# A change to a kernel

A Trainium2 kernel in raw Bass. Each change is traced through the code before it is run; then its result is given, and at the end why.

## The inputs

From the reference program:

~~~python
kernel_name = 'mk_sandwich_d1_jaxref_r8_f89b91'
~~~

The reference program's inputs, by name, type and shape:

~~~text
L0_attn_x: float32 [16, 512, 128]
L0_attn_Wq: float32 [128, 128]
L0_attn_Wk: float32 [128, 128]
L0_attn_Wv: float32 [128, 128]
L0_attn_Wo: float32 [128, 128]
L0_ffn_wqkv: float32 [2, 128, 1536]
L0_ffn_q_scale: float32 [2, 64]
L0_ffn_k_scale: float32 [2, 64]
L0_ffn_wo: float32 [2, 512, 128]
L0_ffn_ln_g: float32 [2, 128]
L0_ffn_ln_b: float32 [2, 128]
L0_ffn_w1: float32 [2, 128, 682]
L0_ffn_b1: float32 [2, 682]
L0_ffn_w2: float32 [2, 341, 128]
L0_ffn_b2: float32 [2, 128]
~~~

## The kernel

This version passes the check below. Parts that the changes do not touch are left out, as marked.

~~~python
from contextlib import ExitStack
import numpy as np
import concourse.bass as bass
from concourse import mybir
B, T, D = 16, 512, 128
P = 128
NT = T // P
STREAMS = 2
ROUNDS = B // STREAMS
LA_HEADS, LA_DH = 16, 8
GROUPS, SLOTS = 4, 4
DEPTH, HEADS, DH, WIN = 2, 8, 64, 64
INNER = HEADS * DH
# ... lines 14 to 20 left out
VW = DH + 1
# ... lines 22 to 28 left out
def _constants():
# ... lines 30 to 54 left out
    q, k = np.arange(WIN)[:, None], np.arange(WIN)[None, :]
    own, before = np.where(k <= q, 0, MASKED), np.where(k >= q, 0, MASKED)
    later = np.concatenate([np.concatenate([own, before], 1), np.concatenate([before, own], 1)], 0)
    first = later.copy()
    first[:WIN, WIN:] = MASKED
    put("mask_first", np.tile(first, (1, 4)))
    put("mask_later", np.tile(later, (1, 4)))
    idx = np.arange(0, DH, 2, dtype=f)
    inv = (f(1.0) / f(10000.0) ** (idx / f(DH))).astype(f)
    t = np.arange(T, dtype=f)
    ang = (t[:, None] * inv[None, :]).astype(f)
    base = ((idx + f(0.4 * DH)) / f(1.4 * DH)).astype(f)
    scale = (base[None, :] ** ((t - T // 2) / f(WIN // 2))[:, None]).astype(f)
    c, s = np.cos(ang), np.sin(ang)
    put("q_cos", rows(np.concatenate([c * scale, c * scale], 1)))
    put("q_sin", rows(np.concatenate([-s * scale, s * scale], 1)))
    put("k_cos", rows(np.concatenate([c / scale, c / scale], 1)))
    put("k_sin", rows(np.concatenate([-s / scale, s / scale], 1)))
    return np.concatenate(parts, 1)
CONSTANTS = _constants()
NCONST = CONST_COLS["mask_first"][0]
NSETUP = CONSTANTS.shape[1] - NCONST
class Step:
    def __init__(self, kind, s, l=0, j=0, n=0):
        self.kind, self.s, self.l, self.j, self.n = kind, s, l, j, n
    def moved(self, by):
        return Step(self.kind, self.s, self.l, self.j, self.n + by)
SPAN = {"qkv_tile": 4.2, "yt": 0.53, "awo": 1.5, "h": 1.5, "sh": 4, "h2t": 1.5, "w1": 7.2, "w2": 3.5, "ln_in": 1.18,
        "norm_in": 2, "ln_attn": 1.5, "norm_attn": 1.5, "ln_mid": 2.55, "norm_mid": 1.4, "ln_ffn": 3,
        "norm_ffn": 1.4, "ln_out": 4.2, "norm_out": 1.4}
LAG = {"phi": 0.85, "at": 1.67, "as": 2.79, "ao": 3.3, "qkt": 1.7, "pt": 1.56, "o": 2.34, "ot": 3.09, "wo": 4.27}
ROUND = 282
PHASES = [{"before": (9.0, 16.9), "linear": (20.7, 54.4), "after": (27.2, 62.6), "qkv0": (62.7, 89.9),
           "attn0": (87.2, 142.4), "ffn0": (142.4, 187.9), "qkv1": (182.8, 229.0), "attn1": (224.7, 262.0),
           "ffn1": (266.2, 281.3)},
          {"before": (93.5, 98.8), "linear": (98.8, 148.9), "after": (145.4, 146.3), "qkv0": (148, 176.9),
           "attn0": (176.8, 214.1), "ffn0": (214.1, 229), "qkv1": (229, 281.8), "attn1": (269.5, 327.7),
           "ffn1": (335.9, 363.9)}]
# ... lines 93 to 98 stand in the diff
def one_by_one(s, l, kinds):
    out, at = [], 0.0
    for kind in kinds:
        out.append((at, Step(kind, s, l)))
        at += SPAN[kind]
    return out, at
def pipelined(s, l, kinds, count):
    out = [(j + LAG.get(kind, 0), Step(kind, s, l, j)) for kind in kinds for j in range(count)]
    return out, count + LAG.get(kinds[-1], 0)
def phase(s, name):
    if name == "before":
        return one_by_one(s, 0, ("ln_in", "norm_in", "yt"))
    if name == "linear":
        return pipelined(s, 0, ("aqkv", "phi", "at", "as", "ao"), NT)
    if name == "after":
        return one_by_one(s, 0, ("awo", "ln_attn", "norm_attn", "ln_mid", "norm_mid"))
    l = int(name[-1])
    if name.startswith("qkv"):
        before, t0 = one_by_one(s, l, ("h",))
        tiles, t1 = pipelined(s, l, ("qkv", "qkt"), NT)
        per_tile = SPAN["qkv_tile"]
        return before + [(t0 + t * per_tile, x) for t, x in tiles], t0 + (t1 + 0.5) * per_tile
    if name.startswith("attn"):
        out, _ = pipelined(s, l, ("s", "pt", "o"), UNITS)
        for kind in ("ot", "wo"):
            out += [(2 * j + 1 + LAG[kind], Step(kind, s, l, j)) for j in range(NT)]
        return out, UNITS + LAG["wo"]
    kinds = ("sh", "ln_ffn", "norm_ffn", "h2t", "w1", "w2") + (("ln_out", "norm_out") if l == DEPTH - 1 else ())
    return one_by_one(s, l, kinds)
def window(engine):
    placed = []
    for s in range(STREAMS):
        at = latest = -1.0
        for name, (start, end) in PHASES[s].items():
            steps, whole = phase(s, name)
            if name.startswith("attn"):
                at = latest = -1.0
            for t, step in sorted(steps, key=lambda x: (x[0], -x[1].j)):
# ... lines 137 to 145 left out
def banks_of(steps, count):
    free, banks = [0.0] * BANKS, {}
    for turn in range(2):
        for time, step in steps:
# ... lines 150 to 156 left out
LN_ORDER = {"ln_in": 0, "ln_attn": 1, "ln_mid": 2, "ln_ffn": 3, "ln_out": 5}
LN_ORDER.update({k.replace("ln_", "norm_"): n for k, n in LN_ORDER.items()})
def order_of(step):
    if step.kind in LN_ORDER:
        return LN_ORDER[step.kind] + (step.l if step.kind.endswith("_ffn") else 0)
    return step.l * tiles_of(step.kind) + step.j
def tiles_of(kind):
    if kind in ("s", "pt", "o"):
        return UNITS
    if kind in ("qkv", "qkt", "ot", "wo", "aqkv", "phi", "at", "as", "ao"):
        return NT
    return 1
def steps_of(kind):
    if kind in LN_ORDER:
        return 6
    return tiles_of(kind) * (DEPTH if kind in ("h", "qkv", "qkt", "s", "pt", "o", "ot", "wo", "sh", "h2t", "w1", "w2") else 1)
class Signal:
    def __init__(self, nc, ctx, name, kind, incs=1, per_inc=1, steps=None):
        self.steps = steps_of(kind) if steps is None else steps
        self.incs, self.per_inc = incs, per_inc
        self.sems = [ctx.enter_context(nc.semaphore(f"{name}_{s}")) for s in range(STREAMS)]
    def start(self):
        return self.steps * self.incs * self.per_inc
    def of(self, step):
        return self.sems[step.s]
    def at(self, i, step, k=None, back=0, order=None):
        k = self.incs if k is None else k
        order = order_of(step) if order is None else order
        fixed = (((step.n + 1) * self.steps + order - back) * self.incs + k) * self.per_inc
        return self.sems[step.s], i.times(self.start()) + fixed
class Round:
    def __init__(self, eng, i):
        self.eng, self.i, self.kept = eng, i, {}
    def times(self, by):
        if isinstance(self.i, int):
            return self.i * by
        if by not in self.kept:
            self.kept[by] = self.eng.snap(self.i * by)
        return self.kept[by]
def build(nc, x, wq, wk, wv, wo_la, wqkv, q_scale, k_scale, wo, ln_g, ln_b, w1, b1, w2, b2, consts, out):
# ... lines 197 to 200 left out
    with ctx:
# ... lines 202 to 213 left out
        wqkv_sb = sb("wqkv_sb", [P, DEPTH, 2, 3 * INNER], f16)
        wo_sb = sb("wo_sb", [P, DEPTH, PAIRS, D])
        w1_sb = sb("w1_sb", [P, DEPTH, 2, 2 * HID], f16)
        w2_sb = sb("w2_sb", [P, DEPTH, 3, D])
        b2_rows = sb("b2_rows", [P, DEPTH, D])
        b1_cols = sb("b1_cols", [P, DEPTH, 2, 3])
        ln_cols = sb("ln_cols", [P, DEPTH, 2])
        rope = sb("rope", [P, DEPTH, 4, NT * DH])
# ... lines 222 to 226 left out
        v_rows = [sb(f"v_rows{s}", [P, NT, HEADS, VW]) for s in range(STREAMS)]
        v_even = [sb(f"v_even{s}", [P, NT, HEADS, VW]) for s in range(STREAMS)]
# ... lines 229 to 257 left out
        o_rows = sb("o_rows", [P, INNER])
        o_cols = sb("o_cols", [P, INNER])
        h2_rows = sb("h2_rows", [P, NT, D])
        h2_whole = h2_rows[:, :, :].rearrange("p j d -> p (j d)")
        h2_cols = sb("h2_cols", [P, 2, T], f16)
        hidden = sb("hidden", [P, 3, T])
        def k_windows(of, ahead, first):
            ap = of[..., first:first + WIN]
            return bass.AP(tensor=ap.tensor, offset=ap.offset, ap=[*ap.ap[:-1], [ODD + ahead, 2], list(ap.ap[-1])])
        def turned_keys(copy, st, b, half):
            rows = slice(half * DH, (half + 1) * DH)
            return copy(k_windows(k_cols[st.s][rows, :, half, :], WIN, st.j * WIN),
                        bank[b[0]][rows, :].rearrange("p (c e n) -> p c e n", c=PAIRS, e=2))
        bank = [ctx.enter_context(nc.psum_tensor(f"bank{b}", [P, 512], f32)) for b in range(BANKS)]
        def signal(name, kind, incs=1, per_inc=1, steps=None):
            return Signal(nc, ctx, name, kind, incs, per_inc, steps)
        pe_yt = signal("pe_yt", "yt")
        pe_aqkv = signal("pe_aqkv", "aqkv")
        pe_at = signal("pe_at", "at")
        pe_as = signal("pe_as", "as", GROUPS)
        pe_ao = signal("pe_ao", "ao")
        pe_awo = signal("pe_awo", "awo")
        pe_h = signal("pe_h", "h")
        pe_qkv = signal("pe_qkv", "qkv", 3)
        pe_qkt = signal("pe_qkt", "qkt", 2)
        pe_s = signal("pe_s", "s")
        pe_pt = signal("pe_pt", "pt")
        pe_o = signal("pe_o", "o")
        pe_ot = signal("pe_ot", "ot")
        pe_wo = signal("pe_wo", "wo")
        pe_sh = signal("pe_sh", "sh")
        pe_h2t = signal("pe_h2t", "h2t")
        pe_w1 = signal("pe_w1", "w1", 6)
        pe_w2 = signal("pe_w2", "w2")
        act_yt = signal("act_yt", "yt")
        act_av = signal("act_av", "aqkv")
        act_slots = signal("act_slots", "as")
# ... lines 295 to 301 stand in the diff
        act_pt = signal("act_pt", "pt")
        act_ot = signal("act_ot", "ot")
        act_h2x = signal("act_h2x", "sh")
        act_h2t = signal("act_h2t", "h2t", 2)
        act_gelu = signal("act_gelu", "w1", 3)
        dve_ln = signal("dve_ln", "ln_in", 4 + 4 + 1 + 4)
        dve_arope = signal("dve_arope", "aqkv", 2)
        dve_aphi = signal("dve_aphi", "aqkv", 2)
        dve_sm = signal("dve_sm", "as", GROUPS)
        dve_ao = signal("dve_ao", "ao", 3)
        dve_state = signal("dve_state", "ao", 2, steps=NT - 1)
        dve_xmid = signal("dve_xmid", "ln_attn", steps=1)
        dve_rope = signal("dve_rope", "qkv", 4)
        dve_k_rotated = signal("dve_k_rotated", "qkv")
        dve_ss = signal("dve_ss", "qkv", 2)
        dve_k = signal("dve_k", "qkt")
        dve_max = signal("dve_max", "s", 2)
        dve_on = signal("dve_on", "o", 2)
        dve_h = signal("dve_h", "h", 2)
        dve_h2t = signal("dve_h2t", "h2t")
        dve_wo = signal("dve_wo", "wo")
        dve_h2 = signal("dve_h2", "sh")
        dve_u = signal("dve_u", "w1", 3)
        dve_w2 = signal("dve_w2", "w2")
        dve_out = signal("dve_out", "ln_out", steps=1)
        pool_rstd = signal("pool_rstd", "ln_in")
        pool_qexp = signal("pool_qexp", "at")
        pool_ar = signal("pool_ar", "aqkv")
# ... lines 330 to 342 stand in the diff
            "w2": [(dve_w2, 1)],
        }
        banks_by_name = banks_of(window("tensor"), {kind: len(of) for kind, of in RELEASED.items()})
        def plan(steps, users):
            taken, users = [], dict(users)
            for step in steps:
                mine = []
                for b, readers in zip(banks_by_name[name_of(step)], RELEASED.get(step.kind, [])):
                    mine.append((b, users.get(b, [])))
                    last = Step("norm_attn", step.s, n=step.n) if step.kind == "awo" else step
                    users[b] = [(sig, k, last) for sig, k in zip(readers[::2], readers[1::2])]
                taken.append(mine)
            return taken, users
        def one_round_on(users):
            return {b: [(sig, k, st.moved(-1)) for sig, k, st in u] for b, u in users.items()}
        def rounds_of(engine):
            body = [x for _, x in window(engine)]
            return ([x for x in body if x.n == 0],
                    body,
                    [x for x in body if x.n < 0])
        first_steps, body_steps, last_steps = rounds_of("tensor")
        first_plan, first_users = plan(first_steps, {})
        _, body_users = plan(body_steps, {})
        before = {b: one_round_on(body_users).get(b, []) + one_round_on(first_users).get(b, []) for b in range(BANKS)}
        body_plan, _ = plan(body_steps, before)
        last_plan, _ = plan(last_steps, before)
        def whole_program(eng, engine, run):
            first, body, last = rounds_of(engine)
            run(Round(eng, 0), first)
            with eng.Fori(1, ROUNDS) as i:
                run(Round(eng, i), body)
            run(Round(eng, ROUNDS), last)
        setup_const = room[:, 4 * D:4 * D + NSETUP]
        whole_wqkv = [q_cols[l][:, :, :].rearrange("p c n -> p (c n)")[:, 0:3 * INNER] for l in range(DEPTH)]
        whole_w1 = [room[:, 4 * D + NSETUP + l * 2 * HID:4 * D + NSETUP + (l + 1) * 2 * HID] for l in range(DEPTH)]
        qk_scale = room[:, 4 * D + NSETUP + DEPTH * 2 * HID:4 * D + NSETUP + DEPTH * 2 * (HID + DH)].rearrange(
            "p (l w c) -> p l w c", l=DEPTH, w=2)
# ... lines 380 to 382 left out
        LOADS = 2 + 4 + DEPTH * (1 + 1 + 1 + 1 + 1 + 1 + 6 + 2 + 2)
        with nc.Block() as block:
            @block.sync
            def _(sp):
                sp.dma_start(const[:, :], consts[:, 0:NCONST]).then_inc(loaded, 16)
                sp.dma_start(setup_const, consts[:, NCONST:NCONST + NSETUP]).then_inc(loaded, 16)
                for n, w in enumerate((wq, wk, wv, wo_la)):
                    sp.dma_start(room[:, n * D:(n + 1) * D], w).then_inc(loaded, 16)
                for l in range(DEPTH):
                    sp.dma_start(whole_wqkv[l], wqkv[l]).then_inc(loaded, 16)
                    sp.dma_start(wo_sb[:, l, :, :], wo[l].rearrange("(c p) n -> p c n", p=P)).then_inc(loaded, 16)
                    sp.dma_start(whole_w1[l], w1[l]).then_inc(loaded, 16)
                    sp.dma_start(w2_sb[:, l, 0:2, :], w2[l, 0:256, :].rearrange("(c p) n -> p c n", p=P)).then_inc(loaded, 16)
                    sp.dma_start(w2_sb[0:HID - 256, l, 2, :], w2[l, 256:HID, :]).then_inc(loaded, 16)
                    sp.dma_start(b2_rows[:, l, :], b2[l:l + 1, :].to_broadcast([P, D])).then_inc(loaded, 16)
                    for half in range(2):
                        for c, (at, n) in enumerate(HID_CHUNKS):
                            sp.dma_start(b1_cols[0:n, l, half, c:c + 1],
                                         b1[l, half * HID + at:half * HID + at + n].unsqueeze(1)).then_inc(loaded, 16)
                    sp.dma_start(ln_cols[:, l, 0:1], ln_g[l].unsqueeze(1)).then_inc(loaded, 16)
                    sp.dma_start(ln_cols[:, l, 1:2], ln_b[l].unsqueeze(1)).then_inc(loaded, 16)
                    sp.dma_start(qk_scale[:, l, 0, :], q_scale[l:l + 1, :].to_broadcast([P, DH])).then_inc(loaded, 16)
                    sp.dma_start(qk_scale[:, l, 1, :], k_scale[l:l + 1, :].to_broadcast([P, DH])).then_inc(loaded, 16)
                for sig in every:
                    for sem in sig.sems:
                        sp.sem_inc(sem, sig.start())
            @block.gpsimd
            def _(pool):
                for s in range(STREAMS):
                    pool.memset(k_cols[s][:, :, :, :], 0.0)
                    pool.memset(v_rows[s][:, :, :, :], 1.0)
# ... lines 414 to 423 left out
            def _(act):
                act.wait_ge(loaded, 16 * LOADS)
                for l in range(DEPTH):
# ... lines 427 to 429 left out
            def _(dve):
                dve.wait_ge(loaded, 16 * LOADS)
                for l in range(DEPTH):
                    for c, (_, n) in enumerate(HID_CHUNKS):
                        of = b1_cols[0:n, l, 0, c:c + 1]
                        dve.tensor_scalar(of, of, W_SCALE, None, ALU.mult)
                    for n, (whole, halves) in enumerate(((whole_wqkv[l], wqkv_sb[:, l, :, :]),
                                                         (whole_w1[l], w1_sb[:, l, :, :]))):
                        dve.wait_ge(halved, 2 * l + n + 1)
                        dve.scalar_tensor_tensor(out=halves[:, 1, :], in0=whole, scalar=W_SCALE, in1=halves[:, 0, :],
                                                 op0=ALU.mult, op1=ALU.subtract)
                dve.tensor_copy(ident_h[:, :], ident)
                dve.tensor_copy(mask_h[:, 0, :], cst("mask_first"))
                dve.tensor_copy(mask_h[:, 1, :], cst("mask_later"))
                for l in range(DEPTH):
                    for w, (names, by) in enumerate(((("q_cos", "q_sin"), QK_SCALE), (("k_cos", "k_sin"), 1.0))):
                        sc = qk_scale[:, l, w, :].rearrange("p (a b) -> p a b", a=2)
                        for c, name in enumerate(names):
                            scales = sc[:, ::-1, :] if c else sc
                            for j in range(NT):
                                dve.scalar_tensor_tensor(
                                    out=rope[:, l, 2 * w + c, j * DH:(j + 1) * DH].rearrange("p (a b) -> p a b", a=2),
                                    in0=cst(name)[:, j * DH:(j + 1) * DH].rearrange("p (a b) -> p a b", a=2),
                                    scalar=by, in1=scales, op0=ALU.mult, op1=ALU.mult)
                for s in range(STREAMS):
                    dve.memset(v_even[s][:, 1:NT, :, :], 1.0)
                    dve.memset(v_even[s][0:WIN, 0, :, :], 1.0)
                    dve.memset(v_even[s][WIN:P, 0, :, :], 0.0)
                dve.wait_ge(turned, 1)
                dve.tensor_copy(w_la[:, :], bank[0][:, 0:3 * D])
                dve.tensor_copy(wo_la_t[:, :], bank[0][:, 3 * D:4 * D])
        with nc.Block() as block:
            @block.sync
            def _(sp):
                def load(i, s, n):
                    st = Step("ln_in", s, n=n)
                    sp.wait_ge(*out_stored.at(i, st, back=1, order=0))
                    sp.dma_start(x_io[s][:, :, :], x[bass.ds(i.i * STREAMS + n * STREAMS + s, 1), :, :].rearrange(
                        "o (j p) d -> p (o j) d", p=P)).then_inc(x_loaded.of(st), 16)
                def store(i, s, n):
                    st = Step("ln_out", s, n=n)
# ... lines 471 to 488 stand in the diff
            def _(pe):
                def take(i, banks, use):
                    b, users = banks[use]
                    for sig, k, st in users:
                        pe.wait_ge(*sig.at(i, st, k, order=0 if sig.steps == 1 else None))
                    return bank[b]
                def yt(i, st, banks):
                    to = take(i, banks, 0)
                    pe.wait_ge(*dve_ln.at(i, Step("ln_in", st.s, n=st.n)))
                    for j in range(NT):
                        mm = pe.transpose(to[:, j * P:(j + 1) * P], y_rows[:, j, :], ident)
                    mm.then_inc(pe_yt.of(st), 1)
                def aqkv(i, st, banks):
                    to = take(i, banks, 0)
                    pe.wait_ge(*act_yt.at(i, Step("yt", st.s, n=st.n)))
                    pe.matmul(to[:, 0:3 * D], y_cols[:, st.j * P:(st.j + 1) * P], w_la[:, :],
                              start=True, stop=True).then_inc(pe_aqkv.of(st), 1)
                def at(i, st, banks):
                    to = take(i, banks, 0)
                    pe.wait_ge(*dve_aphi.at(i, Step("aqkv", st.s, 0, st.j, st.n)))
                    for w in range(2):
                        mm = pe.transpose(to[:, w * P:(w + 1) * P], la_phi[:, st.j, w * D:(w + 1) * D], ident)
                    mm.then_inc(pe_at.of(st), 1)
                def scores_linear(i, st, banks):
                    a = st.j % 2
                    pe.wait_ge(*pool_qexp.at(i, Step("at", st.s, 0, st.j, st.n)))
                    for g in range(GROUPS):
                        to = take(i, banks, g)
                        rows = slice(32 * g, 32 * g + 32)
                        pe.matmul(to[:, :], la_qk_cols[rows, a, P:2 * P],
                                  la_qexp[rows, a, :, :].rearrange("p s q -> p (s q)"),
                                  start=True, stop=True).then_inc(pe_as.of(st), 1)
                def out_linear(i, st, banks):
                    j, a = st.j, st.j % 2
                    to = take(i, banks, 0)
                    pe.wait_ge(*act_av.at(i, Step("aqkv", st.s, 0, j, st.n)))
# ... lines 525 to 532 left out
                    if j > 0:
                        pe.wait_ge(*dve_state.at(i, st, order=j - 1))
# ... lines 535 to 565 left out
                def qkv(i, st, banks):
                    pe.wait_ge(*act_h.at(i, Step("h", st.s, st.l, 0, st.n)))
                    for w in range(3):
                        to = take(i, banks, w)
                        for n, (x_half, w_half) in enumerate(PASSES):
                            if x_half == 1 and w == 0:
                                pe.wait_ge(*dve_h.at(i, Step("h", st.s, st.l, 0, st.n)))
# ... lines 573 to 576 left out
                def qkt(i, st, banks):
                    a = st.j % 2
                    qkv_step = Step("qkv", st.s, st.l, st.j, st.n)
                    for n, w in enumerate((1, 0)):
                        to = take(i, banks, n)
                        pe.wait_ge(*pool_qk.at(i, qkv_step, 1 + n))
                        for c in range(PAIRS):
                            mm = pe.transpose(to[:, c * P:(c + 1) * P], qk_t[:, a, w, 0, c * P:(c + 1) * P], ident)
                        mm.then_inc(pe_qkt.of(st), 1)
                def scores(i, st, banks):
                    j, g = st.j // 2, st.j % 2
                    to = take(i, banks, 0)
                    tile = Step("qkt", st.s, st.l, j, st.n)
                    if g == 0:
                        pe.wait_ge(*act_q.at(i, tile))
                        pe.wait_ge(*dve_k.at(i, tile))
                        pe.wait_ge(*act_k.at(i, tile))
                    pe.matmul(to[:, :], ident_h[:, :], mask_h[:, min(j, 1), :], start=True, stop=False,
                              skip_group_check=True)
                    for c in range(2):
                        pair = 2 * g + c
                        for w in range(2):
                            first = j * WIN
                            keys = k_windows(k_cols[st.s][:, pair, :, :], w * WIN, first)
                            mm = pe.matmul(to[w * WIN:(w + 1) * WIN, c * 256:(c + 1) * 256],
                                           q_cols[st.s][:, pair, j * P + w * WIN:j * P + (w + 1) * WIN], keys,
                                           start=False, stop=True, skip_group_check=True)
                    mm.then_inc(pe_s.of(st), 1)
                def turn_probs(i, st, banks):
                    to = take(i, banks, 0)
                    pe.wait_ge(*act_p.at(i, Step("s", st.s, st.l, st.j, st.n)))
                    for n in range(4):
                        mm = pe.transpose(to[:, n * P:(n + 1) * P], probs[:, st.j % 3, n * P:(n + 1) * P], ident)
                    mm.then_inc(pe_pt.of(st), 1)
                def mix(i, st, banks):
                    j, g = st.j // 2, st.j % 2
                    to = take(i, banks, 0)
# ... lines 614 to 619 stand in the diff
                            values = (v_even if w == 0 else v_rows)[st.s]
                            mm = pe.matmul(to[w * WIN:(w + 1) * WIN, n * VW:(n + 1) * VW],
                                           probs_t[:, st.j % 2, n * P + w * WIN:n * P + (w + 1) * WIN],
                                           values[:, j, 4 * g + n, :], start=True, stop=True)
                    mm.then_inc(pe_o.of(st), 1)
                def turn_out(i, st, banks):
                    to = take(i, banks, 0)
                    pe.wait_ge(*dve_on.at(i, Step("o", st.s, st.l, 2 * st.j + 1, st.n)))
                    for c in range(PAIRS):
                        mm = pe.transpose(to[:, c * P:(c + 1) * P], o_rows[:, c * P:(c + 1) * P], ident)
                    mm.then_inc(pe_ot.of(st), 1)
                def project(i, st, banks):
                    to = take(i, banks, 0)
                    pe.wait_ge(*act_ot.at(i, Step("ot", st.s, st.l, st.j, st.n)))
                    for c in range(PAIRS):
                        mm = pe.matmul(to[:, 0:D], o_cols[:, c * P:(c + 1) * P], wo_sb[:, st.l, c, :],
                                       start=(c == 0), stop=(c == PAIRS - 1))
                    mm.then_inc(pe_wo.of(st), 1)
                def shift(i, st, banks):
                    to = take(i, banks, 0)
                    pe.wait_ge(*dve_wo.at(i, Step("wo", st.s, st.l, NT - 1, st.n)))
                    pe.matmul(to[:, 0:NT * DH], cst("shift"), x_res[st.s][:, :, DH:D], start=True, stop=True)
                    pe.matmul(to[:, DH:NT * DH], cst("wrap"), x_res[st.s][:, 0:NT - 1, DH:D],
                              start=False, stop=True, skip_group_check=True).then_inc(pe_sh.of(st), 1)
                def h2t(i, st, banks):
                    to = take(i, banks, 0)
                    pe.wait_ge(*dve_ln.at(i, Step("ln_ffn", st.s, st.l, 0, st.n)))
                    for j in range(NT):
                        mm = pe.transpose(to[:, j * P:(j + 1) * P], h2_rows[:, j, :], ident)
                    mm.then_inc(pe_h2t.of(st), 1)
                def up(i, st, banks):
                    pe.wait_ge(*act_h2t.at(i, Step("h2t", st.s, st.l, 0, st.n), 1))
                    for half in (1, 0):
                        for c, (at_, n) in enumerate(HID_CHUNKS):
                            to = take(i, banks, c + 3 * (1 - half))
                            for p, (x_half, w_half) in enumerate(PASSES):
# ... lines 656 to 669 left out
                does = {"yt": yt, "aqkv": aqkv, "at": at, "as": scores_linear, "ao": out_linear, "awo": awo, "h": h,
                        "qkv": qkv, "qkt": qkt, "s": scores, "pt": turn_probs, "o": mix, "ot": turn_out,
                        "wo": project, "sh": shift, "h2t": h2t, "w1": up, "w2": down}
                def run(i, steps, planned):
                    for st, banks in zip(steps, planned):
                        if st.kind in does:
                            does[st.kind](i, st, banks)
                run(Round(pe, 0), first_steps, first_plan)
                with pe.Fori(1, ROUNDS) as i:
                    run(Round(pe, i), body_steps, body_plan)
                run(Round(pe, ROUNDS), last_steps, last_plan)
            @block.scalar
            def _(act):
                def copy(to, of):
                    return act.activation(to, of, ACT.Copy)
                def scaled(to, of):
                    return act.activation(to, of, ACT.Copy, scale=1 / W_SCALE)
                def yt(i, st, b):
                    act.wait_ge(*pe_yt.at(i, st))
                    copy(y_cols[:, :], bank[b[0]][:, :]).then_inc(act_yt.of(st), 1)
                def aqkv(i, st, b):
                    act.wait_ge(*pe_aqkv.at(i, st))
                    copy(la_v[:, st.j, :], bank[b[0]][:, 2 * D:3 * D]).then_inc(act_av.of(st), 1)
                def slots_linear(i, st, b):
                    slots = la_vslot[:, st.j % 2, :, :].rearrange("p (g s) w -> p g (s w)", g=GROUPS)
                    values = la_v[:, st.j, :].rearrange("p (g s e) -> p g s e", g=GROUPS, s=SLOTS)
                    act.wait_ge(*act_av.at(i, Step("aqkv", st.s, 0, st.j, st.n)))
                    act.wait_ge(*pe_ao.at(i, Step("ao", st.s, 0, st.j, st.n), back=2))
                    for sl in range(SLOTS):
                        ins = copy(slots[:, :, sl * 32 + sl * LA_DH:sl * 32 + (sl + 1) * LA_DH],
                                   values[:, :, sl, :])
                    ins.then_inc(act_slots.of(st), 1)
                def exp_linear(i, st, b):
                    a = st.j % 2
                    act.wait_ge(*pool_ar.at(i, st))
                    act.activation(la_tb[:, a, :], la_ta[:, a, :], ACT.Exp).then_inc(act_aexp.of(st), 1)
                def at(i, st, b):
                    act.wait_ge(*pe_at.at(i, st))
                    act.wait_ge(*pe_ao.at(i, Step("ao", st.s, 0, st.j, st.n), back=2))
                    copy(la_qk_cols[:, st.j % 2, :], bank[b[0]][:, 0:2 * P]).then_inc(act_at.of(st), 1)
                def h(i, st, b):
                    act.wait_ge(*pe_h.at(i, st))
                    copy(h_cols[0:DH, 0, :], bank[b[0]][0:DH, :]).then_inc(act_h.of(st), 1)
                    copy(h_cols[DH:P, 0, 1:T], bank[b[0]][DH:P, 0:T - 1]).then_inc(act_h.of(st), 1)
                def qkv(i, st, b):
                    a = st.j % 2
                    act.wait_ge(*dve_ss.at(i, st, 1, back=1))
                    for w in range(2):
                        act.wait_ge(*pe_qkv.at(i, st, w + 1))
                        act.activation(qk_sq[:, w * INNER:(w + 1) * INNER], bank[b[w]][:, :],
                                       ACT.Square).then_inc(act_qkv.of(st), 1)
# ... lines 721 to 733 stand in the diff
                    act.wait_ge(*pe_qkt.at(i, st, 2))
                    copy(q_cols[st.s][:, :, st.j * P:(st.j + 1) * P],
                         bank[b[1]][:, :].rearrange("p (c n) -> p c n", c=PAIRS)).then_inc(act_q.of(st), 1)
                def exps(i, st, b):
                    j, g = st.j // 2, st.j % 2
                    act.wait_ge(*dve_max.at(i, st))
                    act.wait_ge(*pe_pt.at(i, st, back=3))
                    for n in range(4):
                        act.activation(probs[:, st.j % 3, n * P:(n + 1) * P], bank[b[0]][:, n * P:(n + 1) * P], ACT.Exp,
                                       bias=s_bias[st.s][:, st.j, n:n + 1],
                                       scale=qk_rnorm[st.s][:, j, 4 * g + n:4 * g + n + 1]).then_inc(act_p.of(st), 1)
                def probs_turned(i, st, b):
                    act.wait_ge(*pe_pt.at(i, st))
                    act.wait_ge(*pe_o.at(i, st, back=2))
                    copy(probs_t[:, st.j % 2, :], bank[b[0]][:, :]).then_inc(act_pt.of(st), 1)
                def out_turned(i, st, b):
                    act.wait_ge(*pe_ot.at(i, st))
                    act.wait_ge(*pe_wo.at(i, st, back=1))
                    copy(o_cols[:, :], bank[b[0]][:, :]).then_inc(act_ot.of(st), 1)
                def shifted(i, st, b):
                    act.wait_ge(*dve_wo.at(i, Step("wo", st.s, st.l, NT - 1, st.n)))
                    copy(h2_rows[:, :, 0:DH], x_res[st.s][:, :, 0:DH]).then_inc(act_h2x.of(st), 1)
                def h2t(i, st, b):
                    act.wait_ge(*pe_h2t.at(i, st))
                    for to in (h2_cols[:, 0, :], h2_whole):
                        act.activation(to, bank[b[0]][:, :], ACT.Identity, bias=ln_cols[:, st.l, 1:2],
                                       scale=ln_cols[:, st.l, 0:1]).then_inc(act_h2t.of(st), 1)
                def gelus(i, st, b):
                    for c, (_, n) in enumerate(HID_CHUNKS):
                        act.wait_ge(*pe_w1.at(i, st, c + 1))
                        act.activation(hidden[0:n, c, :], bank[b[c]][0:n, :], ACT.Gelu, scale=1 / W_SCALE,
                                       bias=b1_cols[0:n, st.l, 1, c:c + 1]).then_inc(act_gelu.of(st), 1)
                does = {"yt": yt, "aqkv": aqkv, "phi": exp_linear, "at": at, "as": slots_linear, "h": h, "qkv": qkv, "qkt": qkt, "s": exps,
                        "pt": probs_turned, "ot": out_turned, "sh": shifted, "h2t": h2t, "w1": gelus}
                def run(i, steps):
                    for st in steps:
                        if st.kind in does:
                            does[st.kind](i, st, banks_by_name[name_of(st)])
                whole_program(act, "scalar", run)
            @block.vector
            def _(dve):
# ... lines 775 to 791 left out
                def ln_in(i, st, b):
                    dve.wait_ge(*x_loaded.at(i, st, order=0))
# ... lines 794 to 804 left out
                def ln_mid(i, st, b):
                    dve.wait_ge(*dve_xmid.at(i, st, order=0))
# ... lines 807 to 816 left out
                def ln_out(i, st, b):
                    dve.wait_ge(*dve_w2.at(i, Step("w2", st.s, DEPTH - 1, 0, st.n)))
                    stats(i, st, lambda j: x_res[st.s][:, j, :])
                def norm_out(i, st, b):
# ... lines 821 to 858 left out
                def out_linear(i, st, b):
                    s, j, of = st.s, st.j, bank[b[0]]
                    dve.wait_ge(*pe_ao.at(i, st))
                    if j < NT - 1:
                        dve.wait_ge(*dve_state.at(i, st, back=1, order=j))
                        dve.tensor_tensor(la_tmp[:, :], of[:, 256:512], cst("block"),
                                          ALU.mult).then_inc(dve_state.of(st), 1)
                        dve.wait_ge(*dve_state.at(i, st, 1, order=j))
# ... lines 867 to 876 left out
                def lower_h(i, st, b):
                    dve.wait_ge(*act_h.at(i, st))
                    dve.tensor_tensor(h_cols[0:DH, 1, :], bank[b[0]][0:DH, :], h_cols[0:DH, 0, :],
                                      ALU.subtract).then_inc(dve_h.of(st), 1)
                    dve.tensor_tensor(h_cols[DH:P, 1, 1:T], bank[b[0]][DH:P, 0:T - 1], h_cols[DH:P, 0, 1:T],
                                      ALU.subtract).then_inc(dve_h.of(st), 1)
# ... lines 883 to 886 left out
                def rope_softmax(i, st, b):
                    s, l, j, a = st.s, st.l, st.j, st.j % 2
                    dve.wait_ge(*pe_qkt.at(i, Step("qkt", s, l, j, st.n), back=2))
                    dve.wait_ge(*act_qkv.at(i, st, 2))
                    dve.wait_ge(*pool_rnorm.at(i, st, back=NT))
                    dve.tensor_reduce(qk_ss[s][:, j, :], qk_sq.rearrange("p (h c) -> p h c", c=DH), AX.X,
# ... lines 893 to 896 left out
                    for w in (1, 0):
                        of = bank[b[w]][:, :]
                        cos = rope[:, l, 2 * w, j * DH:(j + 1) * DH]
                        sin = rope[:, l, 2 * w + 1, j * DH:(j + 1) * DH].rearrange("p (t c) -> p t c", t=2)
                        dve.tensor_tensor(qk_t[:, a, w, 0, :].rearrange("p (h c) -> p h c", c=DH),
                                          of.rearrange("p (h c) -> p h c", c=DH),
                                          cos.unsqueeze(1).to_broadcast([P, HEADS, DH]),
                                          ALU.mult).then_inc(dve_rope.of(st), 1)
                        dve.tensor_tensor(
                            qk_t[:, a, w, 1, :].rearrange("p (h t c) -> p h t c", t=2, c=DH // 2),
                            of.rearrange("p (h t c) -> p h t c", t=2, c=DH // 2)[:, :, ::-1, :],
                            sin.unsqueeze(1).to_broadcast([P, HEADS, 2, DH // 2]),
                            ALU.mult).then_inc(dve_rope.of(st), 1)
                    dve.wait_ge(*dve_rope.at(i, st, 2))
# ... lines 911 to 915 left out
                def maxima(i, st, b):
# ... lines 917 to 922 left out
                    if g == 0:
                        dve.wait_ge(*pool_rnorm.at(i, Step("qkv", st.s, st.l, j, st.n)))
# ... lines 925 to 928 left out
                def divide(i, st, b):
# ... lines 930 to 933 left out
                    dve.reciprocal(o_rden[st.s][:, st.j, :], of[:, :, DH]).then_inc(dve_on.of(st), 1)
# ... lines 935 to 937 left out
                    dve.tensor_tensor(
                        o_rows[:, g * 256:(g + 1) * 256].rearrange("p (h c) -> p h c", c=DH), of[:, :, 0:DH],
                        o_rden[st.s][:, st.j, :].unsqueeze(2).to_broadcast([P, 4, DH]), ALU.mult).then_inc(dve_on.of(st), 1)
# ... lines 941 to 944 left out
                def shifted(i, st, b):
                    dve.wait_ge(*pe_sh.at(i, st))
                    dve.tensor_copy(h2_rows[:, :, DH:D], bank[b[0]][:, 0:NT * DH].rearrange(
# ... lines 948 to 962 left out
                does = {"ln_in": ln_in, "ln_attn": ln_attn, "ln_mid": ln_mid, "ln_ffn": ln_ffn, "ln_out": ln_out,
                        "norm_in": norm_in, "norm_attn": norm_attn, "norm_mid": norm_mid, "norm_ffn": norm_ffn,
                        "norm_out": norm_out, "phi": phi_linear, "h": lower_h, "h2t": lower_h2,
                        "aqkv": rope_linear, "as": mask_linear, "ao": out_linear, "qkv": rope_softmax,
                        "qkt": keys_turned, "s": maxima, "o": divide, "wo": add_attention, "sh": shifted,
                        "w1": gate, "w2": add_ffn}
                def run(i, steps):
                    for st in steps:
                        if st.kind in does:
                            of = Step("awo", st.s) if st.kind in ("ln_attn", "norm_attn") else st
                            does[st.kind](i, st, banks_by_name[name_of(of)])
                whole_program(dve, "vector", run)
            @block.gpsimd
            def _(pool):
# ... lines 977 to 994 left out
                def rotate_softmax(i, st):
                    s, j, a = st.s, st.j, st.j % 2
                    heads = lambda t: t.rearrange("p (h c) -> p h c", c=DH)
# ... lines 998 to 1001 left out
                    inverse_norms(slice(HEADS, 2 * HEADS))
                    pool.wait_ge(*pool_rnorm.at(i, st, 1))
                    pool.wait_ge(*dve_k_rotated.at(i, st))
                    pool.tensor_tensor(heads(qk_t[:, a, 1, 0, :]), heads(qk_t[:, a, 1, 0, :]),
                                       qk_rnorm[s][:, j, HEADS:2 * HEADS].unsqueeze(2).to_broadcast([P, HEADS, DH]),
                                       ALU.mult).then_inc(pool_qk.of(st), 1)
                    pool.wait_ge(*dve_rope.at(i, st, 4))
                    pool.tensor_tensor(qk_t[:, a, 0, 0, :], qk_t[:, a, 0, 0, :], qk_t[:, a, 0, 1, :],
                                       ALU.add).then_inc(pool_qk.of(st), 1)
                    inverse_norms(slice(0, HEADS))
# ... lines 1012 to 1017 left out
                does = {"aqkv": rotate_linear, "at": expand, "qkv": rotate_softmax, "sh": bias}
                does.update({k: rstd for k in LN_ORDER if k.startswith("ln_")})
                def run(i, steps):
                    for st in steps:
                        if st.kind in does:
                            does[st.kind](i, st)
                whole_program(pool, "gpsimd", run)
# ... lines 1025 to 1037 left out
~~~

## The check

Each version is built for the chip and then run in the instruction-level simulator with its race detector on. The run must end, and the outputs must be finite and agree with the reference within bounds. A version can fail by a data race, a semaphore race, a deadlock, NaN or inf, wrong values, a read of memory that it has not written, or a refusal by the build. The simulator fills memory that was never written with NaN and refuses most reads of bytes that still belong to an earlier tile.

## Change 1, to the kernel above

~~~diff
--- before.py
+++ after.py
@@ -93,6 +93,7 @@
 BEHIND = {"tensor": {},
           "vector": {"qkv": 2.5, "s": 1.5, "o": 0.5, "w1": 2.72, "aqkv": 1.35, "qkt": 0.5, "wo": 0.5},
           "scalar": {"qkv": 1, "s": 2.5, "pt": 0.77, "ot": 0.3, "qkt": 0.5, "w1": 1, "aqkv": 0.68, "as": 0.4},
+          "sync": {"ln_in": -5, "qkv": 2.5, "norm_out": 2},
           "gpsimd": {"qkv": 3, "aqkv": 1.27, "ln_attn": 0.7, "sh": 0.74}}
 HOLD = {"yt": 1.8, "aqkv": 6, "at": 1.8, "as": 3.5, "ao": 4, "awo": 5.04, "h": 2, "qkv": 6, "qkt": 2.04, "s": 6.0,
         "pt": 1.5, "o": 2, "ot": 1.8, "wo": 1.5, "sh": 2.4, "h2t": 2, "w1": 8, "w2": 3}
@@ -295,7 +296,7 @@
         act_aexp = signal("act_aexp", "aqkv")
         act_at = signal("act_at", "at")
         act_h = signal("act_h", "h", 2)
-        act_qkv = signal("act_qkv", "qkv", 5)
+        act_qkv = signal("act_qkv", "qkv", 3)
         act_k = signal("act_k", "qkt")
         act_q = signal("act_q", "qkt")
         act_p = signal("act_p", "s", 4)
@@ -330,13 +331,14 @@
         pool_rnorm = signal("pool_rnorm", "qkv", 2)
         pool_qk = signal("pool_qk", "qkv", 2)
         pool_b2 = signal("pool_b2", "sh")
+        v_moved = signal("v_moved", "qkv", 2, 16)
         x_loaded = signal("x_loaded", "ln_in", 1, 16, steps=1)
         out_stored = signal("out_stored", "ln_out", 1, 16, steps=1)
         every = [v for v in list(locals().values()) if isinstance(v, Signal)]
         RELEASED = {
             "yt": [(act_yt, 1)], "aqkv": [(dve_arope, 2)], "at": [(act_at, 1)],
             "as": [(dve_sm, g + 1) for g in range(GROUPS)], "ao": [(dve_ao, 3)], "awo": [(dve_ln, 13)],
-            "h": [(dve_h, 2)], "qkv": [(dve_rope, 4), (dve_rope, 2), (act_qkv, 5)],
+            "h": [(dve_h, 2)], "qkv": [(dve_rope, 4), (dve_rope, 2), (act_qkv, 3)],
             "qkt": [(dve_k, 1, act_k, 1), (act_q, 1)], "s": [(act_p, 4)], "pt": [(act_pt, 1)], "o": [(dve_on, 2)],
             "ot": [(act_ot, 1)], "wo": [(dve_wo, 1)], "sh": [(dve_h2, 1)], "h2t": [(act_h2t, 2)],
             "w1": [(act_gelu, c + 1) for c in range(3)] + [(dve_u, c + 1) for c in range(3)],
@@ -471,18 +473,25 @@
                     sp.wait_ge(*dve_out.at(i, st, order=0))
                     sp.dma_start(out[bass.ds(i.i * STREAMS + n * STREAMS + s, 1), :, :].rearrange(
                         "o (j p) d -> p (o j) d", p=P), x_io[s][:, :, :]).then_inc(out_stored.of(st), 16)
-                first = Round(sp, 0)
-                load(first, 0, 0)
-                load(first, 1, 0)
-                store(first, 0, 0)
-                with sp.Fori(1, ROUNDS) as counter:
-                    i = Round(sp, counter)
-                    load(i, 0, 0)
-                    store(i, 1, -1)
-                    load(i, 1, 0)
-                    store(i, 0, 0)
+                def move_values(i, st):
+                    of, to = v_rows[st.s], v_even[st.s]
+                    sp.wait_ge(*act_qkv.at(i, st))
+                    if st.j < NT - 1:
+                        sp.dma_start(to[0:WIN, st.j, :, :], of[0:WIN, st.j, :, :]).then_inc(v_moved.of(st), 16)
+                        sp.dma_start(to[WIN:P, st.j + 1, :, :], of[WIN:P, st.j, :, :]).then_inc(v_moved.of(st), 16)
+                    else:
+                        for heads in (slice(0, 4), slice(4, 8)):
+                            sp.dma_start(to[0:WIN, st.j, heads, :], of[0:WIN, st.j, heads, :]).then_inc(v_moved.of(st), 16)
+                def run(i, steps):
+                    for st in steps:
+                        if st.kind == "ln_in":
+                            load(i, st.s, st.n)
+                        elif st.kind == "qkv":
+                            move_values(i, st)
+                        elif st.kind == "norm_out":
+                            store(i, st.s, st.n)
+                whole_program(sp, "sync", run)
                 last = Round(sp, ROUNDS)
-                store(last, 1, -1)
                 for s in range(STREAMS):
                     sp.wait_ge(*out_stored.at(last, Step("ln_out", s, n=-1), order=0))
             @block.tensor
@@ -614,6 +623,7 @@
                     tile = Step("qkv", st.s, st.l, j, st.n)
                     if g == 0:
                         pe.wait_ge(*act_qkv.at(i, tile))
+                        pe.wait_ge(*v_moved.at(i, tile))
                     pe.wait_ge(*act_pt.at(i, Step("pt", st.s, st.l, st.j, st.n)))
                     for n in range(4):
                         for w in range(2):
@@ -721,13 +731,6 @@
                     act.wait_ge(*pe_qkv.at(i, st, 3))
                     values = bank[b[2]][:, :].rearrange("p (h d) -> p h d", h=HEADS)
                     scaled(v_rows[st.s][:, st.j, :, 0:DH], values).then_inc(act_qkv.of(st), 1)
-                    if st.j < NT - 1:
-                        scaled(v_even[st.s][0:WIN, st.j, :, 0:DH], values[0:WIN]).then_inc(act_qkv.of(st), 1)
-                        scaled(v_even[st.s][WIN:P, st.j + 1, :, 0:DH], values[WIN:P]).then_inc(act_qkv.of(st), 1)
-                    else:
-                        for heads in (slice(0, 4), slice(4, 8)):
-                            scaled(v_even[st.s][0:WIN, st.j, heads, 0:DH],
-                                   values[0:WIN, heads, :]).then_inc(act_qkv.of(st), 1)
                 def qkt(i, st, b):
                     act.wait_ge(*pe_qkt.at(i, st, 1))
                     turned_keys(copy, st, b, 1).then_inc(act_k.of(st), 1)
~~~

### Trace

1. The hunks, in order.
 - `BEHIND` gains a `"sync"` row, so `window("sync")` can order SP's steps.
 - `act_qkv` falls from 5 increments per step to 3.
 - `v_moved = signal("v_moved", "qkv", 2, 16)` is new: two DMA increments of 16 per qkv step, one semaphore per stream.
 - `RELEASED["qkv"]` frees the third bank at `(act_qkv, 3)`.
 - SP drops its hand-written load and store order, gains `move_values` (v_rows to v_even by DMA), and runs through `whole_program`.
 - PE's `mix` waits on `v_moved` beside `act_qkv`.
 - ACT loses two scaled copies into `v_even` per tile.

2. Does the count of `act_qkv` still match? ACT increments it twice in the Square loop and once at `scaled(v_rows[...])`, which is 3. DVE's printed wait is `act_qkv.at(i, st, 2)`, still the two squares. The bank release at 3 comes after the last read of the values bank, since `v_even` no longer reads PSUM. The count closes on those three `then_inc` calls. Waits on it in left-out lines cannot be judged.

3. Are the moved bytes right? ACT writes `v_rows[:, j, :, 0:DH]`. Column DH holds 1.0 from `pool.memset(v_rows[s]..., 1.0)`, which Block 1 performs. The DMA copies all VW = 65 columns, so the ones column of `v_even` receives 1.0 again.
 - Tile 0: rows 0:64 go to `v_even[0:64, 0]`, and rows 64:128 go to `v_even[64:128, 1]`.
 - Tile 2: rows 64:128 go to slot 3.
 - Tile 3: two DMAs of four heads fill rows 0:64 of slot 3.
 - Slot 0, rows 64:128, keeps DVE's 0.0.

 These are the same targets as the removed copies. Source and destination are SBUF, each keeps its partitions in dim 0, and no PSUM is touched. The operands are legal.

4. Are the semaphore values right? `steps_of("qkv")` is 4 × 2 = 8, so `start()` is 8·2·16 = 256. The signal is created before `every`, so SP adds 256 in setup. In round 0 at n = 0, layer 0, tile 0 waits for ((8+0)·2+2)·16 = 288, tile 1 for 320 and tile 3 for 384. Layer 1, tile 3 waits for 512. Round 1 adds 256, so its first wait is 544. The arithmetic agrees with 32 per tile.

5. Can SP's new order deadlock? With the printed phases, stream 0's `ln_in` is at 9 − 5 = 4. The `ffn1` spans total 26.2, of which 24.8 precede `norm_out`; over 15.1 units that starts near 280.5, and +2 gives 282.5. That is either the end of this round or 0.5 of the next, and both precede the next load at 4. For stream 1, `norm_out` is near 362.4 + 2 = 364.4, which is 82.4 after wrapping, and its load is at 88.5. Each load's `out_stored` wait with back=1 therefore follows the store it needs.

 A move waits only on ACT, and ACT waits on none of the moves directly. The store at 82.4 may hold SP behind stream 1's earlier work, but that work needs only earlier steps. Lines 137 to 145 are left out, so the exact wrap is unseen; the printed figures give no cycle. The final stores run through the `n < 0` steps, or in the last body if unwrapped, and the closing waits on `out_stored` remain.

6. Can ACT overwrite `v_rows` while a layer's DMA still reads it, or can a DMA overwrite `v_even` under `mix`? Every mix of layer l feeds `dve_on`, then `ot` and `wo`; `shift` waits on `dve_wo` for tile NT − 1. The next layer's h and qkv follow that, and then `act_qkv`, which `move_values` waits for. The tile 3 wait (384 in layer 0) requires all eight increments of that layer, so every DMA of the layer has landed by then. Reuse across layers and rounds closes on `pe.wait_ge(*v_moved.at(i, tile))` at the last tile.

7. Does the wait for an earlier tile prove that tile's own DMAs have landed? SP's sequence for stream 0, layer 0 is: wait `act_qkv` tile 0, issue A0 and B0; wait `act_qkv` tile 1, issue A1 and B1; and so on. All increment the same `v_moved_0`. There is no SP wait on `v_moved` anywhere, and `act_qkv` for tile 1 needs only PE and ACT work on tile 1. Neither depends on A0 or B0 finishing, so A0, B0, A1 and B1 may be in flight together.

8. Now the increments for tile 0's wait of 288. From 256, A0 and B0 should supply 32. The Trainium skill's DMA page says a DMA's 16 increments come from engines that finish independently, that completion is not FIFO per issuing engine, and that two DMAs in flight on one semaphore can let a wait pass before the earlier one has fully landed. Suppose A0 has given 16, B0 only 12, and A1's early engines 4: the semaphore reads 288 and `mix` of tile 0 goes on. B0's rows may be missing, or, on another split, A0's rows that this mix reads as `v_even[:, 0, ...]`.

 Each DMA here spans 64 partitions, so it uses 16 engines and such splits exist. The same holds for 320 with A2 and B2 in flight, and for 352 with tile 3's pair.

9. Does anything else close this? PE's `act_qkv.at(i, tile)` covers only ACT's write of `v_rows`. A second semaphore per tile does not exist: `self.sems` has one per stream. The schedule gives the DMAs several units before attention begins (tile 0 near 66, attention near 87), so values will probably be right in timing; but time is not an order. The two DMAs of one tile sharing the semaphore are harmless by themselves, since their full sum is waited for. The finding is the overlap between consecutive tiles.

10. The other shared DMA semaphores differ. `loaded` is waited for only at its total, and `x_loaded` and `out_stored` have one DMA per round, with the store and load chained by waits. Only `v_moved` has intermediate waits under unordered increments.

11. Weighing: copied bytes, counts, bank release and SP order all close as far as printed lines go. The open fault is the wait on `v_moved` that increments of later tiles' DMAs can meet. It exists in every round whatever the timing, so a detector should name it before any wrong value appears. The same wait would also leave the `v_even` read unordered, but the semaphore is the root. The doubt is whether the checker treats DMAs of one queue as completing in order. The forecast is a semaphore race.

Verdict before the run: it fails with a semaphore race (chance of passing: 33 in 100).

### Result

The version failed with a semaphore race.

~~~text
SemaphoreRace: PE (I-934) waits for semaphore $218 v_moved_0 >= 288, which can be met by SP (I-320) (incremented it to 272), SP (I-321) (incremented it to 288) and also by SP (I-329) (incremented it to 368), SP (I-330) (incremented it to 384): on hardware the wait may pass after either.
~~~

## Trying a fix

Steps 7 and 8 found it: 288 on `v_moved_0` is tile 0's wait; SP's I-320 and I-321 are its pair. I-329 and I-330, reaching 368 and 384, are tile 3's. `move_values` must wait for the previous tile's total before issuing, which orders every later increment behind the counted ones.

~~~diff
--- before.py
+++ after.py
@@ -476,4 +476,5 @@
                 def move_values(i, st):
                     of, to = v_rows[st.s], v_even[st.s]
+                    sp.wait_ge(*v_moved.at(i, st, back=1))
                     sp.wait_ge(*act_qkv.at(i, st))
                     if st.j < NT - 1:
~~~

With `back=1`, layer 0's tile 0 waits for 256, the setup value; tile 1 for 288, tile 3 for 352, and round 1's first tile for 512. Each is the total of moves already issued by SP, so no cycle is added. Both streams are covered by `st.s`. The remaining risk is a fault hidden behind the first: the wrapped SP order from left-out lines, or an unordered reuse of `v_rows`. Step 6 argues against the latter. Chance of passing: 85 in 100.

The patched version passed the check.

The run confirms that one added wait clears the reported race; the patched version was not run on a chip. It cures the fault, because a tile's pair is issued only after the previous pair's full count. The price is the overlap of consecutive tiles' moves in one stream, and SP's later work queues behind the wait. "Each is the total of moves already issued by SP" leaves out the 256 of setup's `sem_inc`: every value includes it, and the first is that alone. No other printed place needs mending.

## Why change 1 failed

A wait for at least a count is sound when each increment that it does not count is ordered after the wait or after the counted increments. The Trainium skill's page "DMA: Bandwidth & Descriptors" gives the reason for DMAs: they do not complete in issue order. A chip could be harmed too: `mix` could read `v_even` before its bytes land. Before the change, ACT wrote `v_even` itself and each copy raised `act_qkv` on completion, so PE's one wait on `act_qkv` covered them.

The trace in hindsight. Steps 7 and 8 decided it: no SP wait on `v_moved`, and intermediate waits under unordered completion. Step 9's "the overlap between consecutive tiles" is too narrow, since the message pairs tile 0's wait with tile 3's increments; any later tile of the same layer can contribute. Step 7's "needs only PE and ACT work on tile 1" is false in detail: ACT's `qkv` also waits for `dve_ss` of the tile before, which is DVE's work. That work does not wait for a move in the printed lines either, so the step's conclusion stands. The counts 288, 320, 384, 512 and 544 recount correctly. The result settles step 11's doubt: the checker did not take these DMAs of one queue as completing in order. Step 5 leaned on left-out lines for the wrap; the patched version keeps that order and passed. Step 10's claim that `loaded` is awaited only at its total holds for the printed waits alone. Step 11's remark on the `v_even` read has the same cause, and the added wait removes it as well.

To carry over. When engine copies become DMAs that share a counting semaphore, check whether a later DMA can be in flight at an earlier intermediate wait. If so, either give each in-flight group its own semaphore, with the reader waiting on every group that fills its bytes, or have the issuer wait for the previous group's full count before it issues the next. Issuing the later DMA only after the reader has passed its wait is sound as well.
